# A change to a kernel

A Trainium2 kernel in raw Bass. Each change is traced through the code before it is run; then its result is given, and at the end why.

## The inputs

From the reference program:

~~~python
kernel_name = 'mk_conv_preact_d2_conv_nchw256_r4_b4fd0d'
~~~

The reference program's inputs, by name, type and shape:

~~~text
x: float32 [8, 64, 24, 24]
L0_conv_w_off: float32 [128, 64, 3, 3]
L0_conv_gamma: float32 [64]
L0_conv_beta: float32 [64]
L0_conv_w_pw: float32 [64, 64]
L1_conv_w1: float32 [8, 64]
L1_conv_b1: float32 [8]
L1_conv_w2: float32 [64, 8]
L1_conv_b2: float32 [64]
~~~

## The kernel

This version passes the check below. Parts that the changes do not touch are left out, as marked.

~~~python
import concourse.bass as bass
from concourse import mybir
from contextlib import ExitStack
def deform_conv_then_covariance_attention(nc, x, w_off, gamma, beta, w_pw, w1, b1, w2, b2, out):
    f32 = mybir.dt.float32
    i32 = mybir.dt.int32
    u32 = mybir.dt.uint32
    ALU = mybir.AluOpType
    ACT = mybir.ActivationFunctionType
    AXX = mybir.AxisListType.X
    MAX = bass.bass_isa.ReduceOp.max
    P = 128
    B, C, H, W = x.shape
    HID = w1.shape[0]
    T = B // 2
    PIX = H * W
    HH = H // 2
    Q = HH * W
    GR = W + 4
    GN = GR * GR
    GW = GR * (GR + 1)
    MR, MC = HH + 2, W + 2
    PAIRS = HH + 1
    PC = 2 * W
    CA = (PAIRS + 1) // 2
    BANK = 512
    F0 = BANK - CA * PC
    TP = Q // 3
    MAGIC = 1.5 * 2.0 ** 23
    ITERS = 5
    G2 = B // 2
    OUT_GROUPS = ((0, 3), (3, B))
    OUT_SPLIT = 5
    EPS = 1e-5
    ONE_BITS = 0x3F800000
# ... lines 36 to 40 left out
    with ctx:
        def sb(name, shape, dt=f32):
            return ctx.enter_context(nc.sbuf_tensor(name, shape, dt))
        def sem(name):
            return ctx.enter_context(nc.semaphore(name))
# ... lines 46 to 71 left out
        id15 = sb("ident_times_1_5", [P, C])
# ... lines 73 to 114 left out
        bnv = sb("bn_scalars", [P, 4])
        xr = sb("relu_out", [P, B, Q])
        x1 = sb("x1", [P, B, Q])
        st3 = sb("gn2_stats", [P, B, 6])
        mv3 = sb("gn2_mean_var", [P, B, 2])
        g3 = sb("gn2_group", [P, 3, B, 2])
        q3 = sb("gn2_second_moment", [P, B])
        r3 = sb("gn2_rstd", [P, B])
        nc3 = sb("gn2_center", [P, B])
        xn = sb("centered", [P, B, Q])
        xt = sb("centered_t", [TP, T, 3, 2, 2, C])
        dg = sb("second_moment_share", [P, B])
        tr = sb("trace", [P, T])
        rtr = sb("one_over_trace", [P, T])
        snorm = sb("sqrt_norm", [P, T])
        YZ = sb("ns_y_z", [P, T, 2, C])
        Y15 = sb("ns_y_1_5", [P, T, C])
        Tm = sb("ns_t", [P, T, C])
        u = sb("ns_col_sum", [P, T])
        zu = sb("ns_z_u", [P, T])
        vv = sb("pooled", [P, 2, T])
        hd = sb("hidden", [HID, 2, T])
        att = sb("attention", [P, B])
        ar = sb("attention_rstd", [P, B])
        s1 = sb("out_scale", [P, B])
        c1 = sb("out_shift", [P, B])
        yo = sb("result", [P, B, Q])
        gmap_d = nc.dram_tensor("gmap_scratch", [B * C, GN], f32).ap()
        off_d = nc.dram_tensor("offset_scratch", [P * B * Q, 2], f32).ap()
        off_dv = off_d.rearrange("(p b q) k -> p b (q k)", p=P, b=B)
        ps = ctx.enter_context(nc.psum_tensor("ps", [P, 8, BANK], f32))
        psf = ps[:, 0:4, :].rearrange("p (u k) n -> p u (k n)", u=2)
        pstat = ps[:, 4, :]
        NS_HALF = ((0, T // 2), (T // 2, T))
        P_BANK, YZ_BANK = (0, 3), (1, 2)
        X1_BANK = (0, 1, 2, 3, 5, 6, 7, 0)
        X1_ACT = (0, 4, 5, 6)
        COV_BANK = (7, 3)
        pcov = [ps[:, bank, 0:T // 2 * P].rearrange("p (t c) -> p t c", c=P) for bank in COV_BANK]
        var3 = pstat[:, 128:128 + B]
        stat3 = pstat[:, 64:64 + 6 * B].rearrange("p (m b k) -> p m b k", m=3, b=B)
        x_in = [sem(f"x_tile_in_{t}") for t in range(T)]
        xh_in = sem("x_halves_in")
        w_in = sem("w_off_in")
        small_in = sem("small_inputs_in")
        wpn_zero = sem("w_pw_zeroed")
        pool_steps = sem("pool_steps")
        dve_steps = sem("dve_steps")
        act_steps = sem("act_steps")
        consts = sem("constants_ready")
# ... lines 165 to 208 left out
        x1_early = sem("x1_copied_by_act")
        x1_late = sem("x1_copied_by_dve")
        gn2_mv = sem("gn2_mean_var_ready")
        gn2_ps = sem("gn2_group_in_psum")
        gn2_q = sem("gn2_second_moment_ready")
        gn2_vps = sem("gn2_var_in_psum")
        gn2_sd = sem("gn2_std_ready")
        xn_ok = sem("centered_ready")
        xt_ps = sem("centered_t_in_psum")
        xt_ok = sem("centered_t_ready")
        cov_ps = sem("cov_in_psum")
        dg_ok = sem("second_moment_shares_ready")
        rtr_ok = sem("traces_ready")
        tr_ps = sem("trace_in_psum")
        sn_ok = sem("sqrt_norm_ready")
        y_ok = sem("ns_y_ready")
        p_ps = sem("ns_product_in_psum")
        t_ok = sem("ns_t_ready")
        yz_ps = sem("ns_next_y_z_in_psum")
        yz_ok = [sem(f"ns_y_z_ready_{k}") for k in range(2)]
        vec_ps = sem("ns_vector_in_psum")
        vec_ok = sem("ns_vector_ready")
        hid_ps = sem("hidden_in_psum")
        hid_ok = sem("hidden_ready")
        att_ps = sem("attention_in_psum")
        out_scale_ok = sem("out_scale_ready")
        att_ok = sem("attention_ready")
        yo_ok = [sem(f"result_ready_{k}") for k in range(2)]
        out_done = sem("result_in_dram")
        class Steps:
            def __init__(self, eng, s, base=0, carrier=None):
                self.eng, self.s, self.base, self.n, self.carrier = eng, s, base, 0, carrier
            def then(self, ins):
                self.n = self.n + 1
                ins.then_inc(self.s, 1)
            def wait(self):
                self.eng.wait_ge(self.s, self.base + self.n)
                if self.carrier is not None:
                    self.eng.sem_inc(self.carrier, 1)
            def link(self, ins):
                self.then(ins)
                self.wait()
        def interior(b, p0, r0, c0):
            return gmap[p0:p0 + C, b, 0:GN].rearrange("p (r k) -> p r k", k=GR)[:, r0:r0 + H, c0:c0 + W]
        def conv_window(image_map, first, pairs):
            win = image_map[:, first:first + 2 * GR * pairs].rearrange("p (m k) -> p m k", k=2 * GR)
            return win[:, :, 0:2 * (GR - 2)].rearrange("p m (a k) -> p m a k", a=2)[:, :, :, 0:W]
        def windows(ap, n, step):
            return bass.AP(ap.tensor, ap.offset, [list(ap.ap[0]), [step, n]] + [list(d) for d in ap.ap[1:]])
        def rows(ap):
            return ap.rearrange("p (r k) -> p r k", k=W)
        def rows3(ap):
            return ap.rearrange("p d (r k) -> p d r k", k=W)
        block = ctx.enter_context(nc.Block())
        @block.sync
        def _(sp):
            sp.dma_start(xp_[:, 0, :], x_pair[:, 0, :]).then_inc(x_in[0], 16)
            sp.dma_start(wn[C:P, :], w_off_rows[1]).then_inc(w_in, 16)
            for t in range(1, T):
                sp.dma_start(xp_[:, t, :], x_pair[:, t, :]).then_inc(x_in[t], 16)
            sp.wait_ge(wpn_zero, 1)
            for hh in range(2):
                half = slice(C * hh, C * hh + C)
                sp.dma_start(wpn[half, half], w_pw).then_inc(small_in, 16)
                sp.dma_start(w1n[:, hh, :], w1).then_inc(small_in, 16)
                sp.dma_start(w2n[half, :], w2).then_inc(small_in, 16)
                sp.dma_start(gb[half, 0:1], gamma.rearrange("(c k) -> c k", k=1)).then_inc(small_in, 16)
                sp.dma_start(gb[half, 1:2], beta.rearrange("(c k) -> c k", k=1)).then_inc(small_in, 16)
                sp.dma_start(b2s[half, :], b2.rearrange("(c k) -> c k", k=1)).then_inc(small_in, 16)
            sp.dma_start(b1s[:], b1.rearrange("(c k) -> c k", k=1)).then_inc(small_in, 16)
            def save_map(b):
                sp.dma_start(gmap_d[bass.ds(b * C, C), :], gmap[0:C, b, 0:GN]).then_inc(gmap_saved, 16)
            def save_offsets(b):
                sp.wait_ge(off_ok, b + 1)
                sp.dma_start(off_dv[:, b, :], off[:, b].rearrange("p q k -> p (q k)")).then_inc(off_saved, 16)
# ... lines 284 to 333 left out
            def gather(n):
                pool.wait_ge(rows_ok, n)
                if not isinstance(n, int):
                    pool.sem_inc(pool_held, 1)
                nc.gpsimd.indirect_dma_start(slo[:], None, off_d, bass.IndirectOffsetOnAxis(gidx[:, 0:1], 0)
                                             ).then_inc(slot_off_in, 16)
                nc.gpsimd.indirect_dma_start(slm[:].rearrange("p r k -> p (r k)"), None, gmap_d,
                                             bass.IndirectOffsetOnAxis(gidx[:, 1:2], 0)).then_inc(slot_map_in, 16)
# ... lines 342 to 354 left out
        def _(act):
            act.dma_start(wn[0:C, :], w_off_rows[0]).then_inc(w_in, 16)
            def gn1_std(g, t0, t1):
                act.wait_ge(gn1_v, g)
                nc.scalar.activation(v1[:, t0:t1], v1[:, t0:t1], ACT.Sqrt, bias=eps[:]).then_inc(gn1_sd, 1)
            def normalised(b):
                t, src = b // 2, slice(C * (b % 2), C * (b % 2) + C)
                full = xp_[src, t, :].rearrange("p (r k) -> p r k", k=W)
                return full, dict(func=ACT.Identity, bias=nb1[src, t:t + 1], scale=r1[src, t:t + 1])
            def fill_gmap(b):
                act.wait_ge(maps_zero, b + 1)
                full, gn = normalised(b)
                last = nc.scalar.activation(interior(b, 0, 2, 2), full, **gn)
                if b == 0:
                    last = nc.scalar.activation(interior(b, C, 1, 2), full, **gn)
                last.then_inc(gm_ok, 1)
            def fill_hmap(b):
                full, gn = normalised(b)
                nc.scalar.activation(hmap[0:C, b, 1:MR, 1:1 + W], full[:, 0:MR - 1, :], **gn)
                nc.scalar.activation(hmap[C:P, b, 0:MR - 1, 1:1 + W], full[:, HH - 1:H, :], **gn).then_inc(hm_ok, 1)
            def left_differences(b, par):
                act.wait_ge(dx_ok, b + 1)
                if b >= 2:
                    act.wait_ge(image_done, b)
                nc.scalar.copy(rows3(hrow[:, par]), windows(dx[:, par, 0:HH, 0:W], 3, MC - 1)).then_inc(left_ok, 1)
            def save_offsets(b, par):
                act.wait_ge(conv_ok, b + 1)
                flat = off[:, b].rearrange("p q k -> p (q k)")
                nc.scalar.copy(flat[0:C], psf[0:C, par, F0 + PC:F0 + PC + 2 * Q])
                nc.scalar.copy(flat[C:P], psf[C:P, par, F0:F0 + 2 * Q]).then_inc(off_ok, 1)
            def offset_parts(b, par):
                act.wait_ge(off_ok, b + 1)
                kq = off[:, b].rearrange("p q k -> p k q")
                if b >= 2:
                    act.wait_ge(across, 3 * (b - 2) + 1)
                nc.scalar.activation(pos[:, par], kq, ACT.Relu)
                if b >= 2:
                    act.wait_ge(across, 3 * (b - 2) + 3)
                nc.scalar.activation(ab[:, par], kq, ACT.Abs).then_inc(abs_ok, 1)
            gn1_std(1, 0, 1)
            act.wait_ge(gn1_ok, 1)
            for b in range(2):
                fill_gmap(b)
                fill_hmap(b)
            for b in range(B):
                if b == 0:
                    left_differences(0, 0)
                    gn1_std(2, 1, T)
                    act.wait_ge(gn1_ok, 2)
                    fill_gmap(2)
                save_offsets(b, b % 2)
# ... lines 406 to 410 left out
                if b + 2 < B:
                    fill_hmap(b + 2)
            act.wait_ge(wtrans, 2)
            nc.scalar.copy(wpt[:], ps[:, 7, 0:P])
            nc.scalar.copy(w1t[:], ps[:, 7, P:P + HID])
            nc.scalar.copy(w2t[:], ps[0:HID, 7, 2 * P:3 * P]).then_inc(wready, 1)
            act.wait_ge(image_done, B + 1)
            nc.scalar.activation(xr[:], far[:], ACT.Relu, bias=neg1[:]).then_inc(excess_ok, 1)
            act.wait_ge(excess_ok, 1)
            nc.scalar.activation(xr[:], xr[:], ACT.Sign, accum_out=count[:]).then_inc(count_ok, 1)
            act.wait_ge(bn_v, 1)
            nc.scalar.activation(bnv[:, 0:1], bnv[:, 0:1], ACT.Sqrt, bias=eps[:]).then_inc(bn_sd, 1)
            act.wait_ge(bn_ok, 1)
            for b in range(0, B, 2):
                act.wait_ge(slot_put, b // G2 + 1)
                nc.scalar.activation(xr[:, b:b + 2, :], xd[:, b:b + 2, :], ACT.Relu, bias=bnv[:, 3:4],
                                     scale=bnv[:, 1:2]).then_inc(xr_ok, 1)
            def copy_x1(b):
                act.wait_ge(x1_stats_ok, b + 1)
                nc.scalar.copy(x1[:, b], ps[:, X1_BANK[b], 0:Q]).then_inc(x1_early, 1)
            def gn2_std(g):
                half = slice(G2 * g, G2 * g + G2)
                act.wait_ge(gn2_vps, g + 1)
                nc.scalar.activation(q3[:, half], var3[:, half], ACT.Sqrt, bias=eps[:]).then_inc(gn2_sd, 1)
            def copy_transposed(b):
                act.wait_ge(xt_ps, b + 1)
                nc.scalar.copy(xt[:, b // 2, :, :, b % 2, :].rearrange("p a h c -> p (a h) c"),
                               ps[0:TP, 5 + b % 2, 0:3 * P].rearrange("p (a c) -> p a c", c=C)).then_inc(xt_ok, 1)
            for b in X1_ACT[:2]:
                copy_x1(b)
            gn2_std(0)
            for b in X1_ACT[2:]:
                copy_x1(b)
            for b in range(G2):
                copy_transposed(b)
            gn2_std(1)
            for b in range(G2, B):
                copy_transposed(b)
            act.wait_ge(rtr_ok, 1)
            nc.scalar.activation(snorm[:], tr[:], ACT.Sqrt, scale=1.0 / PIX).then_inc(sn_ok, 1)
            nc.scalar.preload_act_table(ACT.Sigmoid)
            for k in range(ITERS - 2):
                act.wait_ge(yz_ps, 2 * k + 2)
                nc.scalar.copy(YZ[:, T // 2:T].rearrange("p t m c -> p (t m c)"),
                               ps[:, YZ_BANK[1], 0:T * C]).then_inc(yz_ok[1], 1)
            act.wait_ge(hid_ps, 1)
            nc.scalar.activation(hd[:], pstat[0:HID, 256:256 + B].rearrange("p (a n) -> p a n", a=2), ACT.Relu,
                                 bias=b1s[:]).then_inc(hid_ok, 1)
            act.wait_ge(att_ps, 1)
            nc.scalar.activation(att[:].rearrange("p (t par) -> p par t", par=2),
                                 pstat[:, 320:320 + B].rearrange("p (a n) -> p a n", a=2), ACT.Sigmoid,
                                 bias=b2s[:]).then_inc(att_ok, 1)
            act.wait_ge(out_scale_ok, 1)
            for b in range(OUT_SPLIT, B):
                nc.scalar.activation(yo[:, b, :], x1[:, b, :], ACT.Identity, bias=c1[:, b:b + 1],
                                     scale=s1[:, b:b + 1]).then_inc(yo_ok[1], 1)
        @block.tensor
        def _(pe):
            mm = nc.tensor.matmul
            def stay_busy(n, bank):
                for _ in range(n):
                    mm(ps[:, bank, 0:P], ident[:], ident[:], start=True, stop=True)
            def gn1_group(g, t0, t1):
                pe.wait_ge(gn1_mv, g)
                n = 2 * (t1 - t0)
                rhs = mv1[:, t0:t1, :].rearrange("p t k -> p (t k)")
                mm(pstat[:, 2 * t0:2 * t0 + n], pairm[:], rhs, start=True, stop=True)
                mm(pstat[:, 2 * T + 2 * t0:2 * T + 2 * t0 + n], paird[:], rhs, start=True,
                   stop=True).then_inc(gn1_ps, 1)
            pe.wait_ge(consts, 1)
            stay_busy(8, 7)
            pe.wait_ge(mats, 1)
            gn1_group(1, 0, 1)
            pe.wait_ge(wk_ok, 1)
            for k in range(4):
                nc.tensor.transpose(ps[:, 5, P * k:P * k + P], wk[:, 2 * k:2 * k + 2, :].rearrange("p k i -> p (k i)"),
                                    ident[:])
            for k in range(2):
                last = nc.tensor.transpose(ps[0:C, 6, P * k:P * k + P], wk[:, 7 + k, :], ident[:])
            last.then_inc(wtrans, 1)
            stay_busy(4, 7)
            def conv(b, par, copies=0, between=None):
                pe.wait_ge(gm_ok, b + 1)
                columns = between is None
# ... lines 495 to 503 left out
                for m0, m1, col in ((0, CA, F0), (CA, PAIRS, BANK)):
# ... lines 505 to 509 left out
                    if between is not None and m0 == 0:
                        between()
                last.then_inc(conv_ok, 1)
            pe.wait_ge(wready, 1)
            conv(0, 0, between=lambda: gn1_group(2, 1, T))
# ... lines 515 to 521 left out
            nc.tensor.transpose(ps[:, 7, P:P + HID], w1n[:].rearrange("p a n -> p (a n)"), ident[0:HID, 0:HID])
            nc.tensor.transpose(ps[0:HID, 7, 2 * P:3 * P], w2n[:], ident[:]).then_inc(wtrans, 1)
            def start_x1(b):
                mm(ps[:, X1_BANK[b], 0:Q], ident[:], xh[:, b, :], start=True, stop=False)
# ... lines 526 to 533 left out
            mm(pstat[:, 32:34], halfm[:], mv2[:], start=True, stop=True)
            mm(pstat[:, 34:36], halfd[:], mv2[:], start=True, stop=True).then_inc(bn_ps, 1)
            stay_busy(15, 7)
            start_x1(B - 2)
            def pointwise(b):
                pe.wait_ge(xr_ok, b // 2 + 1)
                mm(ps[:, X1_BANK[b], 0:Q], wpt[:], xr[:, b, :], start=False, stop=True).then_inc(pw_ok, 1)
            def gn2_group(g):
                pe.wait_ge(gn2_mv, g + 1)
                rhs = mv3[:, G2 * g:G2 * g + G2, :].rearrange("p b k -> p (b k)")
                for k, mat in enumerate((quadm, quadd, halfm)):
                    at = 64 + 2 * B * k + 2 * G2 * g
                    last = mm(pstat[:, at:at + 2 * G2], mat[:], rhs, start=True, stop=True)
                last.then_inc(gn2_ps, 1)
            def gn2_var(g):
                pe.wait_ge(gn2_q, g + 1)
                half = slice(G2 * g, G2 * g + G2)
                mm(var3[:, half], quadm[:], q3[:, half], start=True, stop=True).then_inc(gn2_vps, 1)
            def transposes(b):
                pe.wait_ge(xn_ok, b + 1)
                if b >= 2:
                    pe.wait_ge(xt_ok, b - 1)
                else:
                    pe.wait_ge(x1_early, X1_ACT.index(X1_BANK.index(5 + b)) + 1)
                for k in range(3):
                    last = nc.tensor.transpose(ps[0:TP, 5 + b % 2, P * k:P * k + P],
                                               xn[:, b, TP * k:TP * k + TP], ident[:])
                last.then_inc(xt_ps, 1)
            def covariance(t):
                pe.wait_ge(xt_ok, 2 * t + 2)
                if t == T // 2:
                    pe.wait_ge(x1_late, X1_BANK.index(COV_BANK[1]))
                if t == 0:
                    pe.wait_ge(x1_early, X1_ACT.index(X1_BANK.index(7)) + 1)
                for k in range(3):
                    for hh in range(2):
                        m = xt[:, t, k, hh].rearrange("p a c -> p (a c)")
                        last = mm(pcov[t // (T // 2)][:, t % (T // 2)], m, m, start=(k == 0 and hh == 0), stop=(k == 2 and hh == 1))
                last.then_inc(cov_ps, 1)
            for b in range(G2 + 2):
                pointwise(b)
            gn2_group(0)
            pointwise(B - 2)
            gn2_var(0)
            pe.wait_ge(x1_early, 1)
            start_x1(B - 1)
            pointwise(B - 1)
            pe.wait_ge(x1_early, 2)
            stay_busy(5, 5)
            pe.wait_ge(gn2_sd, 1)
            gn2_group(1)
            for b in range(G2):
                transposes(b)
            pe.wait_ge(x1_early, len(X1_ACT))
            stay_busy(2, 7)
            gn2_var(1)
            covariance(0)
            covariance(1)
            def products(t0, t1, bank, left, right, width):
                for t in range(t0, t1):
                    for par in range(2):
                        h = slice(C * par, C * par + C)
                        last = mm(ps[h, bank, width * (t - t0):width * (t - t0 + 1)], left[h, t], right[h, t],
                                  start=True, stop=True)
                return last
            def vectors(col, left, right):
                for t in range(T):
                    for par in range(2):
                        h = slice(C * par, C * par + C)
                        last = mm(pstat[h, col + t:col + t + 1], left[h, t], right[h, t:t + 1], start=True, stop=True)
                last.then_inc(vec_ps, 1)
            Y, Z = YZ[:, :, 0], YZ[:, :, 1]
            both = YZ[:].rearrange("p t m c -> p t (m c)")
            def first_products(g):
                pe.wait_ge(y_ok, g + 1)
                products(*NS_HALF[g], P_BANK[g], Y, Y, C).then_inc(p_ps, 1)
            for b in range(G2, B):
                transposes(b)
            pe.wait_ge(dg_ok, 1)
            mm(pstat[:, 192:192 + B], ones[:], dg[:], start=True, stop=True).then_inc(tr_ps, 1)
            covariance(T - 2)
            covariance(T - 1)
            pe.wait_ge(x1_late, G2)
            for g in range(2):
                first_products(g)
            stay_busy(1, 5)
            for k in range(ITERS - 2):
                for g, (t0, t1) in enumerate(NS_HALF):
                    pe.wait_ge(yz_ok[g], k + 1)
                    products(t0, t1, P_BANK[g], Z, Y, C).then_inc(p_ps, 1)
                stay_busy(1, 5)
                for g, (t0, t1) in enumerate(NS_HALF):
                    pe.wait_ge(t_ok, 2 * k + g + 1)
                    products(t0, t1, YZ_BANK[g], Tm, both, 2 * C).then_inc(yz_ps, 1)
                stay_busy(1, 5)
            pe.wait_ge(vec_ok, 1)
            vectors(216, Z, u)
            pe.wait_ge(vec_ok, 2)
            vectors(224, Y, zu)
            pe.wait_ge(vec_ok, 3)
            mm(pstat[0:HID, 256:256 + B], w1t[:], vv[:].rearrange("p a n -> p (a n)"), start=True,
               stop=True).then_inc(hid_ps, 1)
            pe.wait_ge(hid_ok, 1)
            mm(pstat[:, 320:320 + B], w2t[:], hd[:].rearrange("p a n -> p (a n)"), start=True,
               stop=True).then_inc(att_ps, 1)
        @block.vector
        def _(dve):
            v = nc.vector
            steps = Steps(dve, dve_steps)
            link, then, wait = steps.link, steps.then, steps.wait
            v.memset(wpn[:], 0.0).then_inc(wpn_zero, 1)
            v.memset(eps[:], EPS)
            v.memset(vv[:], 0.0)
            v.memset(zero[:], 0.0)
            v.memset(neg1[:], -1.0).then_inc(image_done, 1)
            v.memset(ones[:], 1.0)
            dve.wait_ge(consts, 1)
            def over(m, k):
                g = m[:].rearrange("p (g k) -> p g k", k=k)
                return [g[:, :, j:j + 1].broadcast_to([P, P // k, k]) for j in range(k)]
            idh = ident[:].rearrange("p (h c) -> p h c", h=2)
            h0, h1 = (idh[:, j:j + 1, :].broadcast_to([P, 2, C]) for j in range(2))
            then(v.tensor_tensor(pairm[:].rearrange("p (g k) -> p g k", k=2), *over(ident, 2), ALU.add))
            then(v.tensor_tensor(halfm[:].rearrange("p (h c) -> p h c", h=2), h0, h1, ALU.add))
            link(v.tensor_tensor(id64[:], ident[:, 0:C], ident[:, C:P], ALU.add))
            link(v.tensor_tensor(quadm[:].rearrange("p (g k) -> p g k", k=2), *over(halfm, 2), ALU.add))
            then(v.tensor_scalar(pairm[:], pairm[:], 0.5, None, ALU.mult))
            then(v.tensor_scalar(halfm[:], halfm[:], 0.5, None, ALU.mult))
            then(v.tensor_scalar(id15[:], id64[:], 1.5, None, ALU.mult))
            wait()
            link(v.tensor_scalar(quadm[:], quadm[:], 0.25, None, ALU.mult))
            v.tensor_tensor(paird[:], ident[:], pairm[:], ALU.subtract)
            v.tensor_tensor(halfd[:], ident[:], halfm[:], ALU.subtract)
            v.tensor_tensor(quadd[:], ident[:], quadm[:], ALU.subtract).then_inc(mats, 1)
            def gn1_mean_var(t0, t1):
                for t in range(t0, t1):
                    dve.wait_ge(x_in[t], 16)
                    for k in range(2):
                        then(v.bn_stats(st1[:, t, k, :], xp_[:, t, Q * k:Q * k + Q]))
                wait()
                for t in range(t0, t1):
                    last = v.bn_aggr(mv1[:, t, :], st1[:, t].rearrange("p a n -> p (a n)"))
                last.then_inc(gn1_mv, 1)
            def gn1_scale(g, t0, t1):
                dve.wait_ge(gn1_ps, g)
                view = pstat[:, 0:4 * T].rearrange("p (m t k) -> p m t k", m=2, t=T)
                link(v.tensor_copy(g1[:, :, t0:t1, :], view[:, :, t0:t1, :]))
                dev = g1[:, 1, t0:t1, 0]
                link(v.tensor_tensor(v1[:, t0:t1], dev, dev, ALU.mult))
                v.tensor_tensor(v1[:, t0:t1], v1[:, t0:t1], g1[:, 0, t0:t1, 1], ALU.add).then_inc(gn1_v, 1)
                dve.wait_ge(gn1_sd, g)
                link(v.reciprocal(r1[:, t0:t1], v1[:, t0:t1]))
                v.scalar_tensor_tensor(nb1[:, t0:t1], g1[:, 0, t0:t1, 0], -1.0, r1[:, t0:t1], ALU.mult,
                                       ALU.mult).then_inc(gn1_ok, 1)
# ... lines 688 to 694 left out
            v.tensor_copy(wt[:, 0:4, :].rearrange("p a n -> p (a n)"), ps[:, 5, 0:4 * P])
            v.tensor_copy(wt[0:C, 4:6, :].rearrange("p a n -> p (a n)"), ps[0:C, 6, 0:2 * P]).then_inc(wready, 1)
            gn1_mean_var(1, T)
            def differences(b, par):
                dve.wait_ge(hm_ok, b + 1)
                v.tensor_tensor(dx[:, par], hmap[:, b, :, 1:MC], hmap[:, b, :, 0:MC - 1],
                                ALU.subtract).then_inc(dx_ok, 1)
            def image_step(b, par, ahead=True, current=True, before=True):
                h, g = hrow[:, par], hrow[:, 1 - par]
                if ahead:
# ... lines 705 to 715 left out
                if current:
                    right = windows(dx[:, par, 0:HH, 1:1 + W], 3, MC - 1)
                    v.copy_predicated(rows3(h), windows(rows(pos[:, par, 1, :]), 3, 0).bitcast(i32),
                                      right).then_inc(along, 1)
                if before:
                    dve.wait_ge(across, 3 * b - 2)
                    v.tensor_tensor(vd[:], g[:, 0], g[:, 1], ALU.subtract).then_inc(across, 1)
                if current:
                    dve.wait_ge(along, 3 * b + 1)
                    v.tensor_tensor(h, h, windows(off[:, b, :, 1], 3, 0), ALU.mult).then_inc(along, 1)
                if before:
                    dve.wait_ge(across, 3 * b - 1)
                    v.tensor_tensor(vd[:], vd[:], ab[:, 1 - par, 0], ALU.mult).then_inc(across, 1)
                    dve.wait_ge(across, 3 * b)
                    v.tensor_tensor(xd[:, b - 1], vd[:], g[:, 1], ALU.add).then_inc(image_done, 1)
                if current:
                    dve.wait_ge(along, 3 * b + 2)
                    v.tensor_tensor(rows3(h), rows3(h), windows(hmap[:, b, 0:HH, 1:1 + W], 3, MC),
                                    ALU.add).then_inc(along, 1)
            differences(0, 0)
            gn1_scale(2, 1, T)
# ... lines 737 to 749 left out
            def find_slot(steps):
                link, then = steps.link, steps.then
                for dst, by, mark in ((row, W, then), (img, Q, link)):
                    mark(v.tensor_scalar(dst, at, 1.0 / by, 0.5 / by - 0.5, ALU.mult, ALU.add))
                for dst, mark in ((row, then), (img, link)):
                    mark(v.tensor_scalar(dst, dst, MAGIC, MAGIC, ALU.add, ALU.subtract))
                v.tensor_tensor(gidx[:, 0:1], at, f_row0[:], ALU.add)
                v.scalar_tensor_tensor(gidx[:, 1:2], img, float(C), chan[:], ALU.mult, ALU.add).then_inc(rows_ok, 1)
                then(v.tensor_scalar(maskf, iotaf, at, None, ALU.is_equal))
                then(v.scalar_tensor_tensor(slr[:, 0:1], img, -float(HH), row, ALU.mult, ALU.add))
                link(v.scalar_tensor_tensor(slr[:, 1:2], row, -float(W), at, ALU.mult, ALU.add))
                link(v.tensor_tensor(slr[:], slr[:], rowcol0[:], ALU.add))
# ... lines 762 to 778 left out
            def sampled_stats():
                for b in range(B):
                    last = v.bn_stats(st2[:, b, :], xd[:, b, :])
                return last
# ... lines 783 to 793 left out
            with v.If(more > ONE_BITS):
# ... lines 795 to 797 left out
                with v.Fori(0, rounds) as n:
                    PER = 23
# ... lines 800 to 812 left out
            late = Steps(dve, late_steps)
            link, then, wait = late.link, late.then, late.wait
            link(v.bn_aggr(mv2[:], st2[:].rearrange("p a n -> p (a n)")))
            link(v.tensor_scalar(bnt[:], mv2[:, 0:1], -2.0, None, ALU.mult))
            link(v.scalar_tensor_tensor(bnt[:], slmean[:], float(B * Q - 1), bnt[:], ALU.mult, ALU.add))
            v.scalar_tensor_tensor(mv2[:, 1:2], bnt[:], slmean[:], mv2[:, 1:2], ALU.mult, ALU.add)
            v.tensor_tensor(mv2[:, 0:1], mv2[:, 0:1], slmean[:], ALU.add).then_inc(bn_mv, 1)
            def put_slot(b0, b1):
                v.copy_predicated(xd[:, b0:b1].rearrange("p b q -> p (b q)"),
                                  mask[:, b0:b1].rearrange("p b q -> p (b q)").bitcast(i32),
                                  slval[:].broadcast_to([P, (b1 - b0) * Q])).then_inc(slot_put, 1)
# ... lines 824 to 826 left out
            v.scalar_tensor_tensor(bnv[:, 0:1], g2[:, 1, 0:1], g2[:, 1, 0:1], g2[:, 0, 1:2], ALU.mult,
                                   ALU.add).then_inc(bn_v, 1)
            dve.wait_ge(bn_sd, 1)
            link(v.reciprocal(bnv[:, 1:2], bnv[:, 0:1]))
            link(v.tensor_tensor(bnv[:, 1:2], bnv[:, 1:2], gb[:, 0:1], ALU.mult))
            link(v.scalar_tensor_tensor(bnv[:, 2:3], g2[:, 0, 0:1], -1.0, bnv[:, 1:2], ALU.mult, ALU.mult))
            v.tensor_tensor(bnv[:, 3:4], bnv[:, 2:3], gb[:, 1:2], ALU.add).then_inc(bn_ok, 1)
            put_slot(G2, B)
            def x1_stats(b):
                dve.wait_ge(pw_ok, b + 1)
                v.bn_stats(st3[:, b, :], ps[:, X1_BANK[b], 0:Q]).then_inc(x1_stats_ok, 1)
            def gn2_mean_var(g):
                dve.wait_ge(x1_stats_ok, G2 * g + G2)
                for b in range(G2 * g, G2 * g + G2):
                    last = v.bn_aggr(mv3[:, b], st3[:, b])
                last.then_inc(gn2_mv, 1)
            def gn2_second(g):
                half = slice(G2 * g, G2 * g + G2)
                dve.wait_ge(gn2_ps, g + 1)
                link(v.tensor_copy(g3[:, :, half, :], stat3[:, :, half, :]))
                link(v.tensor_tensor(q3[:, half], g3[:, 1, half, 0], g3[:, 1, half, 0], ALU.mult))
                v.tensor_tensor(q3[:, half], q3[:, half], mv3[:, half, 1], ALU.add).then_inc(gn2_q, 1)
            def center(g):
                half = slice(G2 * g, G2 * g + G2)
# ... lines 851 to 853 left out
                for b in range(G2 * g, G2 * g + G2):
# ... lines 855 to 859 left out
                    v.tensor_scalar(xn[:, b], src, r3[:, b:b + 1], nc3[:, b:b + 1], ALU.mult,
                                    ALU.add).then_inc(xn_ok, 1)
            def copy_x1(b):
                v.tensor_copy(x1[:, b], ps[:, X1_BANK[b], 0:Q]).then_inc(x1_late, 1)
            for b in range(G2):
                x1_stats(b)
# ... lines 866 to 879 left out
            link(v.tensor_tensor(dg[:], dg[:], dg[:], ALU.mult))
            link(v.tensor_tensor(dg[:], dg[:], mv3[:, :, 1], ALU.add))
            link(v.tensor_tensor(dg[:], dg[:], r3[:], ALU.mult))
            v.tensor_tensor(dg[:], dg[:], r3[:], ALU.mult).then_inc(dg_ok, 1)
            dve.wait_ge(tr_ps, 1)
            for par in range(2):
                h = slice(C * par, C * par + C)
                trace = pstat[h, 192:192 + B].rearrange("p (t a) -> p a t", a=2)[:, par]
                link(v.tensor_scalar(tr[h], trace, float(Q), None, ALU.mult))
            v.reciprocal(rtr[:], tr[:]).then_inc(rtr_ok, 1)
            dve.wait_ge(rtr_ok, 1)
            for g, (t0, t1) in enumerate(NS_HALF):
                dve.wait_ge(cov_ps, t1)
                for par in range(2):
                    h = slice(C * par, C * par + C)
                    last = v.tensor_tensor(YZ[h, t0:t1, 0], pcov[g][h, :, h],
                                           rtr[h, t0:t1].unsqueeze(2).broadcast_to([C, t1 - t0, C]), ALU.mult)
                last.then_inc(y_ok, 1)
                dve.wait_ge(y_ok, g + 1)
                v.scalar_tensor_tensor(YZ[:, t0:t1, 1], YZ[:, t0:t1, 0], -0.5, windows(id15[:], t1 - t0, 0), ALU.mult,
                                       ALU.add)
                then(v.tensor_scalar(Y15[:, t0:t1], YZ[:, t0:t1, 0], 1.5, None, ALU.mult))
            wait()
            def of_product(out, half, plus):
                t0, t1 = NS_HALF[half]
                prod = ps[:, P_BANK[half], 0:(t1 - t0) * C].rearrange("p (t c) -> p t c", c=C)
                return v.scalar_tensor_tensor(out, prod, -0.5, plus, ALU.mult, ALU.add)
            for g, (t0, t1) in enumerate(NS_HALF):
                dve.wait_ge(p_ps, g + 1)
                of_product(YZ[:, t0:t1, 0], g, Y15[:, t0:t1]).then_inc(yz_ok[g], 1)
            for k in range(ITERS - 2):
                for g, (t0, t1) in enumerate(NS_HALF):
                    dve.wait_ge(p_ps, 2 * k + g + 3)
                    of_product(Tm[:, t0:t1], g, windows(id15[:], t1 - t0, 0)).then_inc(t_ok, 1)
                dve.wait_ge(yz_ps, 2 * k + 1)
                v.tensor_copy(YZ[:, 0:T // 2].rearrange("p t m c -> p (t m c)"),
                              ps[:, YZ_BANK[0], 0:T * C]).then_inc(yz_ok[0], 1)
            dve.wait_ge(yz_ok[0], ITERS - 1)
            dve.wait_ge(yz_ok[1], ITERS - 1)
            v.reduce_sum(u[:], YZ[:, :, 0], AXX).then_inc(vec_ok, 1)
            dve.wait_ge(vec_ps, 1)
            v.tensor_copy(zu[:], pstat[:, 216:216 + T]).then_inc(vec_ok, 1)
            link(v.tensor_scalar(u[:], u[:], 1.5, None, ALU.mult))
            dve.wait_ge(vec_ps, 2)
            link(v.scalar_tensor_tensor(zu[:], pstat[:, 224:224 + T], -0.5, u[:], ALU.mult, ALU.add))
            dve.wait_ge(sn_ok, 1)
            for par in range(2):
                h = slice(C * par, C * par + C)
                last = v.scalar_tensor_tensor(vv[h, par, :], zu[h], 1.0 / C, snorm[h], ALU.mult, ALU.mult)
            last.then_inc(vec_ok, 1)
            dve.wait_ge(x1_early, len(X1_ACT))
            dve.wait_ge(att_ok, 1)
            link(v.tensor_tensor(ar[:], att[:], r3[:], ALU.mult))
            v.tensor_scalar(s1[:], ar[:], 1.0, None, ALU.add)
            v.scalar_tensor_tensor(c1[:], g3[:, 0, :, 0], -1.0, ar[:], ALU.mult, ALU.mult).then_inc(out_scale_ok, 1)
            dve.wait_ge(out_scale_ok, 1)
            for b in range(OUT_SPLIT):
                v.tensor_scalar(yo[:, b], x1[:, b], s1[:, b:b + 1], c1[:, b:b + 1], ALU.mult,
                                ALU.add).then_inc(yo_ok[0], 1)
_INS = ['x', 'L0_conv_w_off', 'L0_conv_gamma', 'L0_conv_beta', 'L0_conv_w_pw',
        'L1_conv_w1', 'L1_conv_b1', 'L1_conv_w2', 'L1_conv_b2']
_OUTS = [((8, 64, 24, 24), 'float32')]
def kernel(**inputs):
    import numpy as _np
# ... lines 944 to 948 left out
    for name in _INS:
        a = _np.ascontiguousarray(inputs[name])
        arrays[f"in_{name}_dram"] = a
        args.append(nc.dram_tensor(f"in_{name}_dram", a.shape, _mybir.dt.from_np(a.dtype), kind="ExternalInput").ap())
    for i, (shape, dtype) in enumerate(_OUTS):
        dt = _mybir.dt.from_np(_np.dtype(dtype))
        args.append(nc.dram_tensor(f"out_{i}_dram", shape, dt, kind="ExternalOutput").ap())
    deform_conv_then_covariance_attention(nc, *args)
    r = _run(nc, [arrays], core_ids=[0])
    return r.results[0]["out_0_dram"]
~~~

## The check

Each version is built for the chip and then run in the instruction-level simulator with its race detector on. The run must end, and the outputs must be finite and agree with the reference within bounds. A version can fail by a data race, a semaphore race, a deadlock, NaN or inf, wrong values, a read of memory that it has not written, or a refusal by the build. The simulator fills memory that was never written with NaN and refuses most reads of bytes that still belong to an earlier tile.

## Change 1, to the kernel above

~~~diff
--- before.py
+++ after.py
@@ -127,11 +127,8 @@
         tr = sb("trace", [P, T])
         rtr = sb("one_over_trace", [P, T])
         snorm = sb("sqrt_norm", [P, T])
-        YZ = sb("ns_y_z", [P, T, 2, C])
-        Y15 = sb("ns_y_1_5", [P, T, C])
-        Tm = sb("ns_t", [P, T, C])
-        u = sb("ns_col_sum", [P, T])
-        zu = sb("ns_z_u", [P, T])
+        S = sb("ns_s", [P, T, C])
+        X = sb("ns_u_and_factor", [P, T, 1 + C])
         vv = sb("pooled", [P, 2, T])
         hd = sb("hidden", [HID, 2, T])
         att = sb("attention", [P, B])
@@ -146,7 +143,7 @@
         psf = ps[:, 0:4, :].rearrange("p (u k) n -> p u (k n)", u=2)
         pstat = ps[:, 4, :]
         NS_HALF = ((0, T // 2), (T // 2, T))
-        P_BANK, YZ_BANK = (0, 3), (1, 2)
+        Q_BANK, S_BANK = (0, 3), (1, 2)
         X1_BANK = (0, 1, 2, 3, 5, 6, 7, 0)
         X1_ACT = (0, 4, 5, 6)
         COV_BANK = (7, 3)
@@ -221,11 +218,12 @@
         rtr_ok = sem("traces_ready")
         tr_ps = sem("trace_in_psum")
         sn_ok = sem("sqrt_norm_ready")
-        y_ok = sem("ns_y_ready")
-        p_ps = sem("ns_product_in_psum")
-        t_ok = sem("ns_t_ready")
-        yz_ps = sem("ns_next_y_z_in_psum")
-        yz_ok = [sem(f"ns_y_z_ready_{k}") for k in range(2)]
+        t_ok = sem("ns_factor_ready")
+        q_ps = sem("ns_factor_squared_in_psum")
+        q_ok = [sem(f"ns_factor_squared_ready_{k}") for k in range(2)]
+        s_ps = sem("ns_next_s_in_psum")
+        s_ok = sem("ns_next_s_ready")
+        u_ok = sem("ns_first_vector_ready")
         vec_ps = sem("ns_vector_in_psum")
         vec_ok = sem("ns_vector_ready")
         hid_ps = sem("hidden_in_psum")
@@ -255,6 +253,12 @@
             return win[:, :, 0:2 * (GR - 2)].rearrange("p m (a k) -> p m a k", a=2)[:, :, :, 0:W]
         def windows(ap, n, step):
             return bass.AP(ap.tensor, ap.offset, [list(ap.ap[0]), [step, n]] + [list(d) for d in ap.ap[1:]])
+        def a_level(g):
+            t0, t1 = NS_HALF[g]
+            return ps[:, Q_BANK[g], 0:(t1 - t0) * (1 + C)].rearrange("p (t c) -> p t c", c=1 + C)
+        def b_level(g):
+            t0, t1 = NS_HALF[g]
+            return ps[:, S_BANK[g], 0:(t1 - t0) * (1 + C)].rearrange("p (t c) -> p t c", c=1 + C)
         def rows(ap):
             return ap.rearrange("p (r k) -> p r k", k=W)
         def rows3(ap):
@@ -449,10 +453,15 @@
             act.wait_ge(rtr_ok, 1)
             nc.scalar.activation(snorm[:], tr[:], ACT.Sqrt, scale=1.0 / PIX).then_inc(sn_ok, 1)
             nc.scalar.preload_act_table(ACT.Sigmoid)
-            for k in range(ITERS - 2):
-                act.wait_ge(yz_ps, 2 * k + 2)
-                nc.scalar.copy(YZ[:, T // 2:T].rearrange("p t m c -> p (t m c)"),
-                               ps[:, YZ_BANK[1], 0:T * C]).then_inc(yz_ok[1], 1)
+            for k in range(ITERS - 1):
+                act.wait_ge(q_ps, 2 * k + 2)
+                nc.scalar.copy(X[:, T // 2:T], a_level(1)).then_inc(q_ok[1], 1)
+                for g, (t0, t1) in enumerate(NS_HALF):
+                    if k < ITERS - 2:
+                        act.wait_ge(t_ok, 2 * k + g + 3)
+                        if k == 0:
+                            act.wait_ge(u_ok, g + 1)
+                        nc.scalar.copy(S[:, t0:t1], b_level(g)[:, :, 1:1 + C]).then_inc(s_ok, 1)
             act.wait_ge(hid_ps, 1)
             nc.scalar.activation(hd[:], pstat[0:HID, 256:256 + B].rearrange("p (a n) -> p a n", a=2), ACT.Relu,
                                  bias=b1s[:]).then_inc(hid_ok, 1)
@@ -589,24 +598,14 @@
             gn2_var(1)
             covariance(0)
             covariance(1)
-            def products(t0, t1, bank, left, right, width):
+            def products(g, out, left, right):
+                t0, t1 = NS_HALF[g]
                 for t in range(t0, t1):
                     for par in range(2):
                         h = slice(C * par, C * par + C)
-                        last = mm(ps[h, bank, width * (t - t0):width * (t - t0 + 1)], left[h, t], right[h, t],
-                                  start=True, stop=True)
+                        last = mm(out[h, t - t0], left[h, t], right[h, t], start=True, stop=True)
                 return last
-            def vectors(col, left, right):
-                for t in range(T):
-                    for par in range(2):
-                        h = slice(C * par, C * par + C)
-                        last = mm(pstat[h, col + t:col + t + 1], left[h, t], right[h, t:t + 1], start=True, stop=True)
-                last.then_inc(vec_ps, 1)
-            Y, Z = YZ[:, :, 0], YZ[:, :, 1]
-            both = YZ[:].rearrange("p t m c -> p t (m c)")
-            def first_products(g):
-                pe.wait_ge(y_ok, g + 1)
-                products(*NS_HALF[g], P_BANK[g], Y, Y, C).then_inc(p_ps, 1)
+            factor, square, with_u = X[:, :, 1:1 + C], X[:, :, 1:1 + C], X[:]
             for b in range(G2, B):
                 transposes(b)
             pe.wait_ge(dg_ok, 1)
@@ -614,23 +613,26 @@
             covariance(T - 2)
             covariance(T - 1)
             pe.wait_ge(x1_late, G2)
-            for g in range(2):
-                first_products(g)
-            stay_busy(1, 5)
-            for k in range(ITERS - 2):
-                for g, (t0, t1) in enumerate(NS_HALF):
-                    pe.wait_ge(yz_ok[g], k + 1)
-                    products(t0, t1, P_BANK[g], Z, Y, C).then_inc(p_ps, 1)
-                stay_busy(1, 5)
-                for g, (t0, t1) in enumerate(NS_HALF):
+            for k in range(ITERS - 1):
+                for g in range(2):
                     pe.wait_ge(t_ok, 2 * k + g + 1)
-                    products(t0, t1, YZ_BANK[g], Tm, both, 2 * C).then_inc(yz_ps, 1)
-                stay_busy(1, 5)
+                    if k == 1:
+                        pe.wait_ge(u_ok, g + 1)
+                    products(g, a_level(g), factor, with_u).then_inc(q_ps, 1)
+                for g in range(2):
+                    pe.wait_ge(q_ok[g], k + 1)
+                    if k:
+                        pe.wait_ge(s_ok, 2 * k + g - 1)
+                        products(g, b_level(g)[:, :, 1:1 + C], S, square).then_inc(s_ps, 1)
+                    else:
+                        products(g, b_level(g), S, with_u).then_inc(s_ps, 1)
+            pe.wait_ge(t_ok, 2 * ITERS)
+            for t in range(T):
+                for par in range(2):
+                    h = slice(C * par, C * par + C)
+                    last = mm(pstat[h, 216 + t:217 + t], factor[h, t], X[h, t, 0:1], start=True, stop=True)
+            last.then_inc(vec_ps, 1)
             pe.wait_ge(vec_ok, 1)
-            vectors(216, Z, u)
-            pe.wait_ge(vec_ok, 2)
-            vectors(224, Y, zu)
-            pe.wait_ge(vec_ok, 3)
             mm(pstat[0:HID, 256:256 + B], w1t[:], vv[:].rearrange("p a n -> p (a n)"), start=True,
                stop=True).then_inc(hid_ps, 1)
             pe.wait_ge(hid_ok, 1)
@@ -644,6 +646,7 @@
             v.memset(wpn[:], 0.0).then_inc(wpn_zero, 1)
             v.memset(eps[:], EPS)
             v.memset(vv[:], 0.0)
+            v.memset(X[:, :, 0:1], 1.0)
             v.memset(zero[:], 0.0)
             v.memset(neg1[:], -1.0).then_inc(image_done, 1)
             v.memset(ones[:], 1.0)
@@ -892,40 +895,27 @@
                 dve.wait_ge(cov_ps, t1)
                 for par in range(2):
                     h = slice(C * par, C * par + C)
-                    last = v.tensor_tensor(YZ[h, t0:t1, 0], pcov[g][h, :, h],
+                    last = v.tensor_tensor(S[h, t0:t1], pcov[g][h, :, h],
                                            rtr[h, t0:t1].unsqueeze(2).broadcast_to([C, t1 - t0, C]), ALU.mult)
-                last.then_inc(y_ok, 1)
-                dve.wait_ge(y_ok, g + 1)
-                v.scalar_tensor_tensor(YZ[:, t0:t1, 1], YZ[:, t0:t1, 0], -0.5, windows(id15[:], t1 - t0, 0), ALU.mult,
-                                       ALU.add)
-                then(v.tensor_scalar(Y15[:, t0:t1], YZ[:, t0:t1, 0], 1.5, None, ALU.mult))
-            wait()
-            def of_product(out, half, plus):
-                t0, t1 = NS_HALF[half]
-                prod = ps[:, P_BANK[half], 0:(t1 - t0) * C].rearrange("p (t c) -> p t c", c=C)
-                return v.scalar_tensor_tensor(out, prod, -0.5, plus, ALU.mult, ALU.add)
-            for g, (t0, t1) in enumerate(NS_HALF):
-                dve.wait_ge(p_ps, g + 1)
-                of_product(YZ[:, t0:t1, 0], g, Y15[:, t0:t1]).then_inc(yz_ok[g], 1)
-            for k in range(ITERS - 2):
+                link(last)
+                v.scalar_tensor_tensor(X[:, t0:t1, 1:1 + C], S[:, t0:t1], -0.5, windows(id15[:], t1 - t0, 0), ALU.mult,
+                                       ALU.add).then_inc(t_ok, 1)
+            for k in range(ITERS - 1):
+                t0, t1 = NS_HALF[0]
+                dve.wait_ge(q_ps, 2 * k + 1)
+                v.tensor_copy(X[:, t0:t1], a_level(0)).then_inc(q_ok[0], 1)
                 for g, (t0, t1) in enumerate(NS_HALF):
-                    dve.wait_ge(p_ps, 2 * k + g + 3)
-                    of_product(Tm[:, t0:t1], g, windows(id15[:], t1 - t0, 0)).then_inc(t_ok, 1)
-                dve.wait_ge(yz_ps, 2 * k + 1)
-                v.tensor_copy(YZ[:, 0:T // 2].rearrange("p t m c -> p (t m c)"),
-                              ps[:, YZ_BANK[0], 0:T * C]).then_inc(yz_ok[0], 1)
-            dve.wait_ge(yz_ok[0], ITERS - 1)
-            dve.wait_ge(yz_ok[1], ITERS - 1)
-            v.reduce_sum(u[:], YZ[:, :, 0], AXX).then_inc(vec_ok, 1)
+                    dve.wait_ge(s_ps, 2 * k + g + 1)
+                    v.scalar_tensor_tensor(X[:, t0:t1, 1:1 + C], b_level(g)[:, :, 1:1 + C], -0.5,
+                                           windows(id15[:], t1 - t0, 0), ALU.mult, ALU.add).then_inc(t_ok, 1)
+                    if k == 0:
+                        v.tensor_copy(X[:, t0:t1, 0], b_level(g)[:, :, 0]).then_inc(u_ok, 1)
             dve.wait_ge(vec_ps, 1)
-            v.tensor_copy(zu[:], pstat[:, 216:216 + T]).then_inc(vec_ok, 1)
-            link(v.tensor_scalar(u[:], u[:], 1.5, None, ALU.mult))
-            dve.wait_ge(vec_ps, 2)
-            link(v.scalar_tensor_tensor(zu[:], pstat[:, 224:224 + T], -0.5, u[:], ALU.mult, ALU.add))
             dve.wait_ge(sn_ok, 1)
             for par in range(2):
                 h = slice(C * par, C * par + C)
-                last = v.scalar_tensor_tensor(vv[h, par, :], zu[h], 1.0 / C, snorm[h], ALU.mult, ALU.mult)
+                last = v.scalar_tensor_tensor(vv[h, par, :], pstat[h, 216:216 + T], 1.0 / C, snorm[h], ALU.mult,
+                                              ALU.mult)
             last.then_inc(vec_ok, 1)
             dve.wait_ge(x1_early, len(X1_ACT))
             dve.wait_ge(att_ok, 1)
~~~

### Trace

**Step 1. Hunks in order.**
- SBUF: `YZ`, `Y15`, `Tm`, `u`, `zu` go. `S` [128,T,64] and `X` [128,T,65] come. SBUF shrinks.
- Banks: `Q_BANK = (0, 3)`, `S_BANK = (1, 2)`.
- Semaphores: `y_ok`, `p_ps`, `yz_ps`, `yz_ok` go. `t_ok` is reused, and `q_ps`, `q_ok[2]`, `s_ps`, `s_ok`, `u_ok` come, one more in all.
- Helpers: `a_level(g)` and `b_level(g)` are views [128, 2, 65] of those banks.
- ACT: copies `a_level(1)` to `X`, and `b_level` to `S`.
- PE: `products` takes an output view. There is a new loop of 4 trips, and one vector product instead of two.
- DVE head: a memset of `X[:, :, 0:1]` to 1.0.
- DVE tail: the loop is rewritten, and `vv` now reads `pstat` directly.

**Step 2. Does the algebra still give the same vector?** B = 8, T = 4, `NS_HALF` = (0,2),(2,4), ITERS = 5.

The old code built Y = A·T0·T1·T2·T3 and ended with `1.5 u - 0.5 Y Z u`, which is the fifth factor T4 applied to Y's row sums. The new code starts with S = A and X = [1 | T0].
- Trip k = 0: a = T0·[1 | T0] = [T0·1 | T0²]. Then b = A·[T0·1 | T0²], so S1 = A·T0², T1 = 1.5I − 0.5·S1, and column 0 becomes A·T0·1.
- Trip k = 1: a = [T1·u | T1²], b = S1·T1², giving T2.
- Trips 2 and 3 give T3 and T4, with u = T3·T2·T1·A·T0·1 after trip 3.
- The last product applies `factor`, now T4.

All factors are polynomials in A, so they commute and are symmetric up to rounding. The transpose that a matmul applies to its stationary operand therefore changes nothing. Old Z·Y equals S, so the T sequence matches. The scale `1.0 / C` times `snorm` is kept. Over four trips a small eigenvalue's error grows at most by about 2.25 per trip, from fp32 rounding, which is small. The values agree.

**Step 3. Shapes and legality.** `out[h, t - t0]` is [64,65] or [64,64], `left[h, t]` is [64,64], and `right[h, t]` is [64,65] or [64,64], the same as its output. Two images of 65 columns fill 130 fp32 columns, inside one 512-column bank. Output halves start at partitions 0 and 64, matching the operand starts. The two row tiles write different quadrants, and the Trainium skill's PSUM page puts the row-tile collision at one bank and quadrant. Each matmul has start and stop, so nothing accumulates and cleared bits do no harm.

The `scalar_tensor_tensor` calls have one PSUM input (`b_level` or `pstat`) and one SBUF input, or two SBUF inputs both starting at partition 0. ACT copies [128,2,65] to [128,2,65] and [128,2,64] to [128,2,64]. Every PSUM access is 4-byte. Legal.

**Step 4. First reads of `X` and `S`: who wrote them?** Column 0 comes from `v.memset(X[:, :, 0:1], 1.0)`. It carries no increment, but later DVE instructions do, and the skill's VectorE queue is strict FIFO with the next unheld-by-wait instruction only starting close behind. Is completion really established before PE's read? Between them DVE executes many waits whose values depend on its later increments, such as `link(last)`, long before `t_ok`. That closes it.

The factor columns are written with `.then_inc(t_ok, 1)`, and PE waits `t_ok` for 1 (g = 0) and 2 (g = 1). `S` is written by two half-partition instructions. `link(last)` waits for the later one before the factor reads `S`, the same DVE queue running the earlier one ahead of it. No NaN read is found.

**Step 5. Banks on entry.** Bank 0 last held images 0 and 7, and banks 1 and 2 images 1 and 2. Image 0 is copied by ACT, for which PE already did `pe.wait_ge(x1_early, 1)`. The four others (1, 2, 3, 7) are DVE's, under `pe.wait_ge(x1_late, G2)`. Bank 3 holds `pcov[1]`, read by DVE for g = 1. PE's write there waits `t_ok` 2, which follows that read through `link`. While DVE reads bank 3, PE may write bank 0 for g = 0, a different bank. The body of `center` is partly left out, but this change does not touch it.

**Step 6. Trip k = 0.**
- PE: `q_ps` reaches 1, 2. DVE at `q_ps` 1 copies bank 0 into `X[:, 0:2]`, `q_ok[0]` = 1. ACT at `q_ps` 2 copies bank 3 into `X[:, 2:4]`, `q_ok[1]` = 1. PE's reads of `X` are over by then.
- PE: b products wait `q_ok[g]` 1 and write banks 1 and 2; `s_ps` = 1, 2.
- DVE: at `s_ps` 1 rewrites the factor of half 0 (`t_ok` 3) and column 0 (`u_ok` 1). At `s_ps` 2 it does half 1 (`t_ok` 4, `u_ok` 2). ACT's earlier write of half 1 is ordered through `q_ok[1]`, PE and `s_ps`.
- ACT: waits `t_ok` 2·0+g+3 = 3, 4 and `u_ok` 1, 2, then copies banks 1 and 2 into `S`, `s_ok` 1, 2.

Could ACT and DVE read one bank together? ACT waits for both DVE reads of that bank, the second through `u_ok`. While ACT reads bank 1, DVE is in bank 2. Could ACT overwrite `S` under PE? `t_ok` 3 implies `s_ps` 1, hence PE's read is finished.

**Step 7. Trip k = 1.** PE waits `t_ok` 3, 4 and, by `if k == 1`, `u_ok` 1, 2, so column 0 is in place. It overwrites banks 0 and 3, whose readers finished under `q_ok` 1. The b products wait `q_ok[g]` 2 and `s_ok` 2·1+g−1 = 1, 2, which covers both the new `S` and ACT's read of the bank about to be written. They skip column 0 of the bank, and no later reader takes it: both readers use `1:1 + C`.

**Step 8. Trips 2, 3 and the tail.** At k = 2 PE waits `t_ok` 5, 6 and `s_ok` 3, 4; ACT supplied 3, 4 in its k = 1 trip after `t_ok` 5, 6. Column 0 now comes with the a copy, covered by `q_ok` waited in the previous trip. At k = 3 PE needs `t_ok` 7, 8, `q_ok` 4 and `s_ok` 5, 6. ACT makes three trips of `S` copies (k < 3), total 6, so the count fits. `t_ok` ends at 2 + 8 = 10 = `2 * ITERS`, PE's last wait. `X[:, 2:4, 0]` from ACT is covered by `q_ok[1]` 4.

Is there a cycle? ACT's k-th `S` copies need only `s_ps` of trip k through DVE, and PE's next a products need `t_ok`, not `s_ok`. PE's next b products need `s_ok` from copies already enabled. ACT then reaches the next `q_ps`. Progress is always possible.

**Step 9. Semaphore hygiene and tail.** Each new semaphore has one incrementing engine, and its waits are in that engine's order. `vec_ps` is 1 once, and `vec_ok` is now 1 once, with PE's waits for 2 and 3 removed. `vv` reads bank 4 after `vec_ps` 1; PE writes it again only after `vec_ok` 1. `snorm` is guarded by `sn_ok`. The `Y15` step loses its `then` together with its `wait()`, so no count is left hanging. Removed `stay_busy` calls wrote only bank 5, which nothing reads afterwards.

**Step 10. Weighing.** No fault survived. The riskiest new access is ACT's read of `b_level(g)` into `S` beside DVE's two reads of the same bank and PE's next write there. `act.wait_ge(t_ok, 2 * k + g + 3)` with `act.wait_ge(u_ok, g + 1)`, and PE's `pe.wait_ge(s_ok, 2 * k + g - 1)`, close it. The remaining doubt is the unseen lines and the check's tolerance. The forecast is a pass.

Verdict before the run: it passes the check (chance of passing: 92 in 100).

### Result

The version passed the check. It also gave the right result on a Trainium2 chip.

## Why change 1 passed

A near version failed with a data race:

~~~text
PsumBankConflict: PSUM bank conflict (core 0): Activation READ(ps) and the earlier DVE READ(ps) both use PSUM bank 1, partitions 0-31, and nothing orders them: the earlier instruction is DVE instruction #217 and engine Activation is only synchronized with DVE instructions through #216.
Prior Instruction I-1453 : DVE TensorCopy out=[dt.float32@ns_u_and_factor_set:[[260, 128], [65, 2]]] in=[dt.float32@ps_set+512:[[4096, 128], [65, 2]]]  update:S[ns_first_vector_ready]++1
Current Instruction I-398 : ACT TensorCopy wait:S[ns_factor_ready]>=3 out=[dt.float32@ns_s_set:[[256, 128], [1, 128]]] in=[dt.float32@ps_set+513:[[4096, 128], [65, 2], [1, 64]]]  update:S[ns_next_s_ready]++1
~~~

From that version to this one:

~~~diff
--- before.py
+++ after.py
@@ -460,4 +460,6 @@
                     if k < ITERS - 2:
                         act.wait_ge(t_ok, 2 * k + g + 3)
+                        if k == 0:
+                            act.wait_ge(u_ok, g + 1)
                         nc.scalar.copy(S[:, t0:t1], b_level(g)[:, :, 1:1 + C]).then_inc(s_ok, 1)
             act.wait_ge(hid_ps, 1)
~~~

The easiest place to break was PSUM bank 1 (and bank 2) on the first trip. After `s_ps`, DVE reads each bank twice when `k == 0`: the factor instruction, which carries `t_ok`, then `v.tensor_copy(X[:, t0:t1, 0], b_level(g)[:, :, 0])`, which carries `u_ok`. ACT then reads the same bank for `S`. Waiting for `t_ok` covers only the first DVE read. `act.wait_ge(u_ok, g + 1)` under `if k == 0` covers the second; on later trips the second read does not exist, so `t_ok` is enough.

The near version lacks exactly those two lines. Its message names the pair: the DVE TensorCopy with free step 65 and count 2 (`[65, 2]`) that updates `ns_first_vector_ready` (instruction #217), against the ACT copy that waits `ns_factor_ready` >= 3, both in bank 1, with ACT synchronized only through #216. The columns are disjoint (offsets 512 and 513), yet the pair is refused.

The deciding rule is in the message and on the Trainium skill's PSUM page: two engines on one bank and quadrant at once collide, reads against reads included. On a chip that page reports an error and wrong data for such reads; the near version has no chip run shown here.

The trace in hindsight. The forecast was right. Step 6 decided it, asking whether ACT and DVE read one bank together and closing it with `u_ok`; step 10 ranked that access as the riskiest.

Step 9 holds: `t_ok` is raised by DVE alone and waited on by ACT and PE with rising counts, and the last printed reader of bank 5 is `copy_transposed`, which comes before the removed calls. For the memset, the support is what step 4 names, the later DVE instructions and waits before `t_ok`.

The pass settles the doubt about tolerance. Step 5 left part of `center` open.

To carry over. When one engine reads a PSUM bank twice and another engine reads it next, check that the second engine waits for the last of those reads, even if the columns are disjoint and no data passes between them.
